# A change to a kernel

A Trainium2 kernel in raw Bass. Each change is traced through the code before it is run; then its result is given, and at the end why.

## The inputs

From the reference program:

~~~python
kernel_name = 'mk_recurrent_d1_jaxref_r8_101bc4'
_drawn_inputs = setup_inputs
def setup_inputs(seed: int=0):
    np.random.seed(seed)
    _w = jnp.asarray
    def _L0_attn_setup():
        import math
        import jax, jax.numpy as jnp
        import numpy as np
        B, N, D, H = (8, 128, 256, 16)
        d = D // H
        key = jax.random.key(seed)
        ks = jax.random.split(key, 4)
        scale = 1.0 / math.sqrt(D)
        x = jax.random.normal(ks[0], (B, N, D), dtype=jnp.float32)
        Wq = jax.random.normal(ks[1], (D, D), dtype=jnp.float32) * scale
        Wk = jax.random.normal(ks[2], (D, D), dtype=jnp.float32) * scale
        Wv = jax.random.normal(ks[3], (D, D), dtype=jnp.float32) * scale
        bq = jnp.zeros((D,), dtype=jnp.float32)
        bk = jnp.zeros((D,), dtype=jnp.float32)
        bv = jnp.zeros((D,), dtype=jnp.float32)
        return {'x': x, 'Wq': Wq, 'bq': bq, 'Wk': Wk, 'bk': bk, 'Wv': Wv, 'bv': bv}
    _L0_attn_in = _L0_attn_setup()
    def _L0_ffn_setup():
        import jax, jax.numpy as jnp
        import numpy as np
        E, H, I = (8, 256, 512)
        TOP_K = 1
        B, S = (1, 256)
        key = jax.random.key(seed)
        ks = jax.random.split(key, 7)
        std = 0.02
        return {'hidden_states': jax.random.normal(ks[0], (B, S, H), dtype=jnp.float32), 'router_w': jax.random.normal(ks[1], (E, H), dtype=jnp.float32) * std, 'gate_up_proj': jax.random.normal(ks[2], (E, H, 2 * I), dtype=jnp.float32) * std, 'down_proj': jax.random.normal(ks[3], (E, I, H), dtype=jnp.float32) * std, 'shared_gate_w': jax.random.normal(ks[4], (H, I), dtype=jnp.float32) * std, 'shared_up_w': jax.random.normal(ks[5], (H, I), dtype=jnp.float32) * std, 'shared_down_w': jax.random.normal(ks[6], (I, H), dtype=jnp.float32) * std}
    _L0_ffn_in = _L0_ffn_setup()
    _d = {'L0_attn_x': _L0_attn_in['x'], 'L0_attn_Wq': _L0_attn_in['Wq'], 'L0_attn_bq': _L0_attn_in['bq'], 'L0_attn_Wk': _L0_attn_in['Wk'], 'L0_attn_bk': _L0_attn_in['bk'], 'L0_attn_Wv': _L0_attn_in['Wv'], 'L0_attn_bv': _L0_attn_in['bv'], 'L0_ffn_router_w': _L0_ffn_in['router_w'], 'L0_ffn_gate_up_proj': _L0_ffn_in['gate_up_proj'], 'L0_ffn_down_proj': _L0_ffn_in['down_proj'], 'L0_ffn_shared_gate_w': _L0_ffn_in['shared_gate_w'], 'L0_ffn_shared_up_w': _L0_ffn_in['shared_up_w'], 'L0_ffn_shared_down_w': _L0_ffn_in['shared_down_w']}
    _x0 = _d['L0_attn_x']
    _d['L0_attn_x'] = jax.random.normal(jax.random.fold_in(jax.random.key(seed), 1), (16, 256, 256), dtype=_x0.dtype)
    del _x0
    return _d
def setup_inputs(seed=0):
    import zlib
    import numpy as np
    out = dict(_drawn_inputs(seed))
    spreads = {'L0_attn_bq': (0.0, 0.8), 'L0_attn_bk': (0.0, 0.8), 'L0_attn_bv': (0.0, 0.8)}
    factors = {'L0_attn_Wq': 8.0,
     'L0_attn_Wk': 8.0,
     'L0_attn_Wv': 8.0,
     'L0_ffn_router_w': 8.0,
     'L0_ffn_gate_up_proj': 8.0,
     'L0_ffn_down_proj': 8.0,
     'L0_ffn_shared_gate_w': 4.722,
     'L0_ffn_shared_up_w': 4.683,
     'L0_ffn_shared_down_w': 4.657}
    for name, (base, spread) in spreads.items():
        noise = np.random.default_rng([zlib.crc32(name.encode()), seed]).standard_normal(out[name].shape)
        drawn = base * np.exp(spread * noise) if base else spread * noise
        out[name] = jnp.asarray(drawn.astype(out[name].dtype))
    for name, factor in factors.items():
        out[name] = (out[name] * factor).astype(out[name].dtype)
    return out
~~~

## The kernel

This version passes the check below. Parts that the changes do not touch are left out, as marked.

~~~python
from contextlib import ExitStack
import concourse.bass as bass
from concourse import mybir
F32, F32R, I32 = mybir.dt.float32, mybir.dt.float32r, mybir.dt.int32
ACT = mybir.ActivationFunctionType
ALU = mybir.AluOpType
AX = mybir.AxisListType
P = 128
B, N, D, H = 16, 256, 256, 16
DH = D // H
T = B * N
TT = T // P
KD = D // P
E, F = 8, 512
KF = F // P
SLOTS = TT + E - 1
UH = 8
UNITS = B * H // UH
UW = UH * N
RING = 4
EPS = 1e-5
# ... lines 22 to 28 stand in the diff
        eng.wait_ge(sem, value)
def build(nc, x, wq, wk, wv, bq, bk, bv, rw, wgu, wdn, wsg, wsu, wsd, out):
    ctx = ExitStack()
    with ctx:
        at = [16512]
        def sb(name, shape, dt=F32):
            n = 4
            for k in shape[1:]:
                n *= k
            t = nc.alloc_sbuf_tensor_at(name, shape, dt, offset=at[0])
            at[0] += (n + 31) // 32 * 32
            assert at[0] <= SBUF_END, (name, at[0])
            return t
        def sem(name):
            return ctx.enter_context(nc.semaphore(name))
        xn_d = nc.dram_tensor("xn_d", [T, D], F32, kind="Internal").ap()
        xs_d = nc.dram_tensor("xs_d", [SLOTS * P, D], F32, kind="Internal").ap()
# ... lines 46 to 54 left out
        SG = late[:, 0:KD * 2 * F].rearrange("p (k f) -> p k f", k=KD)
        SD = late[:, KD * 2 * F:].rearrange("p (k f) -> p k f", k=KF)
        PT = late[:, 0:2048].rearrange("p (k c) -> p k c", k=2)
        xst = late[:, 2048:3072].rearrange("p (s j c) -> p s j c", s=2, j=2)
        wg_at = at[0]
        WG = sb("WG", [P, E, KD, 2 * F])
        WD = sb("WD", [P, E, KF, D])
# ... lines 62 to 70 stand in the diff
        var = sb("var", [P, TT])
        root = sb("root", [P, TT])
        rstd = sb("rstd", [P, TT])
        tmp = sb("tmp", [P, TT])
        lg = sb("lg", [P, TT, E])
        oh = sb("oh", [P, TT, E])
        em8 = sb("em8", [P, TT, E])
# ... lines 78 to 84 left out
        before = sb("before", [P, P])
# ... lines 86 to 93 left out
        QP = [sb(f"QP{w}", [P, UW], F32R) for w in range(RING)]
        KP = [sb(f"KP{w}", [P, UW], F32R) for w in range(RING)]
# ... lines 96 to 98 left out
        V = sb("V", [P, 2, 2, H, 2 * DH])
        WQKV = sb("WQKV", [P, 3, KD, D])
        RW = sb("RW", [P, KD, E])
# ... lines 102 to 121 left out
        o1 = sb("o1", [P, 2, D])
        ob = sb("ob", [P, 2, D])
        idx3 = sb("idx3", [P, 2], I32)
        ps = ctx.enter_context(nc.psum_tensor("ps", [P, 8, 512], F32))
        SA = [ps[:, 2 * a:2 * a + 2, :].rearrange("p b (h k) -> p (b h) k", k=N) for a in range(2)]
        ST, PV, MISC = 4, 6, 7
        x_in = [sem(f"x_in{c}") for c in range(4)]
# ... lines 129 to 135 stand in the diff
        pads_set = sem("pads_set")
        xst_in, xa_in = [sem(f"xst_in{p}") for p in range(2)], [sem(f"xa_in{p}") for p in range(2)]
        xt_ready, xt_copied = sem("xt_ready"), sem("xt_copied")
        qk_ready, qk_hi, qk_lo = sem("qk_ready"), sem("qk_hi"), sem("qk_lo")
        qk_out = [sem(f"qk_out{w}") for w in range(RING)]
        packed = [sem(f"packed{w}") for w in range(RING)]
        v_ready, v_copied = sem("v_ready"), sem("v_copied")
        s_ready, s_reduced = sem("s_ready"), sem("s_reduced")
        mt_ready, m_hi, m_lo = sem("mt_ready"), sem("m_hi"), sem("m_lo")
        m_in = [sem(f"m_in{w}") for w in range(RING)]
        st_ready, exp_done, pv_done, o_copied = sem("st_ready"), sem("exp_done"), sem("pv_done"), sem("o_copied")
        ot_ready, inv_done, normed, s_added, s_out = (sem("ot_ready"), sem("inv_done"), sem("normed"), sem("s_added"),
                                                      sem("s_out"))
        xr_ready, scattered = sem("xr_ready"), [sem(f"scattered{j}") for j in range(2)]
        wg_in, sh_in = sem("wg_in"), sem("sh_in")
        xin_in = [sem(f"xin_in{p}") for p in range(2)]
        xf_ready, xf_copied = sem("xf_ready"), sem("xf_copied")
        gate_ready, up_ready, silu_done, h_done = sem("gate_ready"), sem("up_ready"), sem("silu_done"), sem("h_done")
        ht_ready, ht_copied, y_ready, y_copied = sem("ht_ready"), sem("ht_copied"), sem("y_ready"), sem("y_copied")
        y_out = [sem(f"y_out{p}") for p in range(2)]
        idx_set = sem("idx_set")
        batches_sent, tiles_fetched = sem("batches_sent"), sem("tiles_fetched")
        r_in, fin_in = [sem(f"r_in{p}") for p in range(2)], [sem(f"fin_in{p}") for p in range(2)]
# ... lines 159 to 172 stand in the diff
        def exists(i, w, ahead):
            return not isinstance(i, int) or RING * i + w + ahead < UNITS
        def slot_use(i, w):
# ... lines 176 to 202 stand in the diff
            return (h, 0) if p else (h - 1, 1)
        def shared_use(h, p):
            return h - ((SLOTS + 1 - p) // 2 - 1)
        @block.sync
        def _(sp):
            xv = x.rearrange("(t p) c -> p t c", p=P)
            for c in range(4):
                sp.dma_start(x_all[:, 8 * c:8 * c + 8, :], xv[:, 8 * c:8 * c + 8, :]).then_inc(x_in[c], 16)
            for a, w in enumerate((wq, wk, wv)):
                sp.dma_start(WQKV[:, a, :, :], w.rearrange("(k p) c -> p k c", p=P)).then_inc(const_in, 16)
            sp.dma_start(RW[:, :, :], rw.rearrange("(k p) e -> p k e", p=P)).then_inc(const_in, 16)
# ... lines 214 to 228 stand in the diff
            def store_qk(i, w):
                s, _ = slot_use(i, w)
                sp.wait_ge(qk_hi, count(i, w, 1, 1))
                sp.wait_ge(qk_lo, count(i, w, 1, 1))
                sp.dma_start(qk_d[bass.ds(count(i, w), 1), :, :, :, :].rearrange("u a l p t -> p (u a l) t"),
                             stag[:, :, :, :].rearrange("p a l t -> p (a l) t").bitcast(F32)).then_inc(qk_out[s], 16)
# ... lines 235 to 247 left out
            def max_rows(i, w):
                s, _ = slot_use(i, w)
                sp.wait_ge(m_hi, count(i, w, 1, 1))
                sp.wait_ge(m_lo, count(i, w, 1, 1))
                for l in range(2):
                    sp.dma_start(QP[s][MROW + l:MROW + l + 1, :].bitcast(F32).rearrange("o (r q) -> o r q", q=P),
                                 mm[:, l, :].bitcast(F32)).then_inc(m_in[s], 16)
            for b in range(2):
# ... lines 256 to 273 stand in the diff
                    wait(sp, s_added, count(i, w, 1, 0))
                    if not (isinstance(i, int) and RING * i + w == 0):
# ... lines 276 to 283 stand in the diff
            def body(i):
# ... lines 285 to 309 stand in the diff
                    sp.dma_start(sl[:, p, :], s_d[bass.ds(row, P), :]).then_inc(fin_in[p], 16)
                    sp.dma_start(xl[:, p, :], x[bass.ds(row, P), :]).then_inc(fin_in[p], 16)
                if last == "routed":
                    sp.wait_ge(y_copied, q)
                    sp.dma_start(ys_d[bass.ds(q * P - P, P), :], yb[:, p1, :]).then_inc(y_out[p1], 16)
                if last == "shared":
                    sp.wait_ge(o_done, q - FIRST_SHARED)
                    sp.dma_start(out[bass.ds(q * P - (1 + FIRST_SHARED) * P, P), :], ob[:, p1, :])\
                      .then_inc(o_out[p1], 16)
            turn.engine = sp
            turns(turn)
            for p in range(2):
                sp.wait_ge(o_out[p], 16 * TT // 2)
# ... lines 323 to 329 stand in the diff
            g.iota(em8i[:, :, :], pattern=[[0, TT], [1, E]], base=-E, channel_multiplier=0).then_inc(pool_const, 1)
            g.iota(steps_i[:, :, :], pattern=[[0, E], [P, TT]], base=0, channel_multiplier=0).then_inc(pool_const, 1)
            g.iota(slot_i[:, :, :], pattern=[[1, SLOTS + 1], [0, E]], base=0, channel_multiplier=0)\
             .then_inc(pool_const, 1)
# ... lines 334 to 342 left out
            pool.wait_ge(pads_set, 2 * RING)
            g.memset(V[:, :, :, :, DH:DH + 1].rearrange("p a b h c -> p (a b h) c"), 1.0).then_inc(pads_set, 1)
            pool.wait_ge(pads_set, 2 * RING + 1)
            for w in range(RING):
# ... lines 347 to 357 stand in the diff
                for j in range(2):
                    wait(pool, scattered[j], b * 16)
                    g.tensor_copy(idx2[:, j:j + 1], dest[:, bass.ds(b * 2 + j, 1)]).then_inc(xr_ready, 1)
                    g.tensor_tensor(xr[:, j, :], xa[:, par, j, :],
                                    score[:, bass.ds(b * 2 + j, 1)].to_broadcast([P, D]), ALU.mult).then_inc(xr_ready, 1)
# ... lines 363 to 367 left out
            def add_xn(i, w):
                m, par = w % 2, (w // 2) % 2
                pool.wait_ge(normed, count(i, w, 1, 1))
                cols = slice(P * m, P * m + P)
                g.tensor_tensor(sst[:, :, cols], sst[:, :, cols], xa[:, par, :, cols], ALU.add).then_inc(s_added, 1)
            def body(i):
                for w in range(RING):
                    if w % 2 == 0:
# ... lines 376 to 384 stand in the diff
                        for k in range(2):
                            pool.wait_ge(y_out[k], 16 * ((SLOTS + 1 - k) // 2))
                    pool.wait_ge(y_copied, q - 1)
                    g.tensor_copy(idx3[:, p:p + 1], dest[:, bass.ds(q - FIRST_SHARED, 1)]).then_inc(idx_set, 1)
                    pool.wait_ge(idx_set, q - (FIRST_SHARED - 1))
                    pool.sem_inc(tiles_fetched, 1)
                    g.indirect_dma_start(out=rb[:, p, :], out_offset=None, in_=ys_d,
                                         in_offset=bass.IndirectOffsetOnAxis(ap=idx3[:, p:p + 1], axis=0))\
                     .then_inc(r_in[p], 16)
                if last == "shared":
                    use = shared_use(h1, p1)
                    pool.wait_ge(z_silu, q - FIRST_SHARED)
                    pool.wait_ge(fin_in[p1], use * 32)
                    g.tensor_tensor(o1[:, p1, :], gz[:, p1, :], sl[:, p1, :], ALU.mult).then_inc(gated, 1)
                    pool.wait_ge(gated, q - FIRST_SHARED)
                    wait(pool, o_out[p1], use * 16 - 16)
                    g.tensor_tensor(ob[:, p1, :], o1[:, p1, :], xl[:, p1, :], ALU.add).then_inc(o_done, 1)
            turn.engine = pool
            turns(turn)
        @block.scalar
        def _(act):
            a_ = nc.scalar
# ... lines 407 to 418 stand in the diff
                act.wait_ge(xt_ready, b + 1)
                a_.activation(xT[:, par, :, :].rearrange("p k c -> p (k c)"), ps[:, MISC, :], ACT.Copy)\
                  .then_inc(xt_copied, 1)
            def hi_parts(i, w):
                act.wait_ge(qk_ready, count(i, w, 1, 1))
                if not (isinstance(i, int) and RING * i + w == 0):
                    s, use = slot_use(i, w - 1) if w % RING else (RING - 1, i + w // RING)
                    act.wait_ge(qk_out[s], use * 16)
                for a in range(2):
                    ins = a_.activation(stag[:, a, 0, :], ps[:, MISC, a * N:(a + 1) * N], ACT.Identity,
                                        bias=bqk[:, a, w % 2:w % 2 + 1])
                ins.then_inc(qk_hi, 1)
            def max_hi(i, w):
# ... lines 432 to 435 left out
                a_.mul(mm[:, 0, :], ps[0:16, MISC, 0:P], -1.0).then_inc(m_hi, 1)
            act.wait_ge(const_in, 16 * 7)
            xt_copy(0, 0)
            hi_parts(0, 0)
            hi_parts(0, 1)
# ... lines 441 to 446 stand in the diff
                act.wait_ge(st_ready, count(i, w, 8, c + 1))
                if hp == 0:
                    wait(act, pv_done, count(i, w, 4, 2 * gr + kt - 1))
                a_.activation(PT[:, kt, hp * 512:hp * 512 + 512], ps[:, ST + c % 2, :], ACT.Exp,
                              scale=DH ** -0.5).then_inc(exp_done, 1)
            def o_copy(i, w, gr):
                act.wait_ge(pv_done, count(i, w, 4, 2 * gr + 2))
# ... lines 454 to 459 stand in the diff
                    max_hi(i, w + 1)
# ... lines 461 to 472 stand in the diff
                    step(i, w)
            pairs(act, body)
            def xf_copy(h, p):
                q = q_of(h, p)
                act.wait_ge(xf_ready, q + 1)
                wait(act, up_ready, q - 1)
# ... lines 479 to 485 stand in the diff
                    wait(act, h_done, q - 1)
                    a_.activation(sgb[:, p, :], ps[:, 2 * p, :], ACT.Silu).then_inc(silu_done, 1)
                if nxt:
                    xf_copy(*((h, 1) if p == 0 else (h + 1, 0)))
                if last == "shared":
                    act.wait_ge(y_copied, q)
                    a_.activation(gz[:, p1, :], yb[:, p1, :], ACT.Silu).then_inc(z_silu, 1)
# ... lines 493 to 495 left out
        def _(dve):
# ... lines 497 to 502 left out
            for c in range(4):
                dve.wait_ge(x_in[c], 16)
                for t in range(8 * c, 8 * c + 8):
                    ins = v.bn_stats(stats[:, t, :], x_all[:, t, :])
            chain(ins)
            for t in range(TT):
                ins = v.bn_aggr(mv[:, t, :], stats[:, t, :])
            chain(ins)
            v.tensor_copy(mean[:, :], mv[:, :, 0])
            v.tensor_scalar(var[:, :], mv[:, :, 1], EPS, None, ALU.add).then_inc(var_done, 1)
            dve.wait_ge(root_done, 1)
            chain(v.reciprocal(rstd[:, :], root[:, :]))
            chain(v.tensor_tensor(tmp[:, :], rstd[:, :], rstd[:, :], ALU.mult))
            chain(v.tensor_tensor(tmp[:, :], tmp[:, :], var[:, :], ALU.mult))
# ... lines 517 to 529 stand in the diff
            v.tensor_copy(slot_f[:, :, :], slot_i[:, :, :])
            dve.wait_ge(lg_ready, TT)
            chain(v.tensor_copy(lg[:, :, :].rearrange("p t e -> p (t e)"), ps[:, MISC, 0:TT * E]))
            chain(v.reduce_max(tmp[:, :], lg[:, :, :], AX.X))
# ... lines 534 to 546 left out
            for e in range(E):
                ins = v.tensor_tensor_scan(incl[:, :, e], lg[:, :, 0], cand[:, :, e], 0.0, ALU.mult, ALU.add)
# ... lines 549 to 568 left out
            def lo_parts(i, w):
                dve.wait_ge(qk_hi, count(i, w, 1, 1))
                for a in range(2):
                    ins = v.scalar_tensor_tensor(stag[:, a, 1, :], ps[:, MISC, a * N:(a + 1) * N],
                                                 bqk[:, a, w % 2:w % 2 + 1], stag[:, a, 0, :].bitcast(F32),
                                                 ALU.add, ALU.subtract)
                ins.then_inc(qk_lo, 1)
            def v_copy(n_done, par, j):
                dve.wait_ge(v_ready, n_done)
                v.tensor_tensor(V[:, par, j, :, 0:DH], ps[:, MISC, 0:D].rearrange("p (h d) -> p h d", d=DH),
                                bvb[:, :].rearrange("p (h d) -> p h d", d=DH), ALU.add).then_inc(v_copied, 1)
            def reduce_chunk(i, w, a):
                j, gr = a // 2, a % 2
                dve.wait_ge(s_ready, count(i, w, 4, a + 1))
                v.reduce_max(mx[:, w % 2, 4 * gr:4 * gr + 4, j], SA[a % 2], AX.X).then_inc(s_reduced, 1)
# ... lines 584 to 587 left out
            def norm(i, w):
# ... lines 589 to 596 left out
                for gr in range(2):
                    col = P * (w % 2) + 4 * DH * gr
                    ins = v.tensor_tensor(sst[:, :, col:col + 4 * DH].rearrange("p j (h d) -> p j h d", d=DH),
                                          o[:, gr, :, :, 0:DH], inv[:, gr, :, :, :].to_broadcast([P, 2, 4, DH]), ALU.mult)
                ins.then_inc(normed, 1)
            lo_parts(0, 0)
            lo_parts(0, 1)
            dve.wait_ge(pads_set, 3 * RING + 1)
            v_copy(1, 0, 0)
# ... lines 606 to 638 stand in the diff
                    wait(dve, y_ready, q - 2)
                    v.tensor_copy(hTs[:, p1, :, :].rearrange("p k c -> p (k c)"), ps[:, 4, :]).then_inc(ht_copied, 1)
                if kind:
                    dve.wait_ge(silu_done, q + 1)
                    dve.wait_ge(up_ready, q + 1)
                    wait(dve, ht_ready, q - 1)
# ... lines 645 to 661 left out
        def _(pe):
            mmul = nc.tensor.matmul
            pe.wait_ge(pool_const, 8)
            pe.wait_ge(const_in, 16 * 7)
            def transpose(dst, src):
# ... lines 667 to 692 stand in the diff
            mmul(ps[:, ST + 1, 0:TT * E], ones[:, :], hot, start=True, stop=True).then_inc(rank_ready, 1)
            pe.wait_ge(routed, 1)
            def xt(b, par, nth):
                pe.wait_ge(xst_in[par], nth * 16)
                for j in range(2):
                    for k in range(KD):
                        ins = transpose(ps[:, MISC, k * N + j * P:k * N + (j + 1) * P],
                                        xst[:, par, j, k * P:(k + 1) * P])
                ins.then_inc(xt_ready, 1)
            def qk(i, w, par):
                m = w % 2
                for a in range(2):
                    for k in range(KD):
                        ins = mmul(ps[:, MISC, a * N:(a + 1) * N], WQKV[:, a, k, m * P:(m + 1) * P], xT[:, par, k, :],
                                   start=(k == 0), stop=(k == KD - 1))
                ins.then_inc(qk_ready, 1)
            def v_tile(par, j):
                for k in range(KD):
                    ins = mmul(ps[:, MISC, 0:D], xT[:, par, k, j * P:(j + 1) * P], WQKV[:, 2, k, :],
                               start=(k == 0), stop=(k == KD - 1))
                ins.then_inc(v_ready, 1)
            def scores(i, w, a):
                s, use = slot_use(i, w)
                j, gr = a // 2, a % 2
                if a == 0:
                    pe.wait_ge(packed[s], use * 64)
                wait(pe, s_reduced, count(i, w, 4, a - 1))
                for h in range(4):
                    c = (4 * gr + h) * N
                    ins = mmul(SA[a % 2][:, h, :], QP[s][0:SPLIT_ROWS, c + j * P:c + (j + 1) * P],
                               KP[s][0:SPLIT_ROWS, c:c + N], start=True, stop=True)
                ins.then_inc(s_ready, 1)
# ... lines 725 to 727 left out
            def scores_t(i, w, c):
                s, use = slot_use(i, w)
                gr, kt, hp = c // 4, c // 2 % 2, c % 2
                if c == 0:
                    pe.wait_ge(m_in[s], use * 32)
                wait(pe, exp_done, count(i, w, 8, c - 1))
                for h in range(2):
                    col = (4 * gr + 2 * hp + h) * N
                    ins = mmul(ps[:, ST + c % 2, h * N:(h + 1) * N], KP[s][:, col + kt * P:col + (kt + 1) * P],
                               QP[s][:, col:col + N], start=True, stop=True)
                ins.then_inc(st_ready, 1)
            def weighted(i, w, gr, kt):
                pe.wait_ge(exp_done, count(i, w, 8, 4 * gr + 2 * kt + 2))
                if kt == 0:
                    wait(pe, o_copied, count(i, w, 2, gr))
                for h in range(4):
                    head = UH * (w % 2) + 4 * gr + h
                    ins = mmul(ps[32 * h:32 * h + 32, PV, 0:N], V[:, (w // 2) % 2, kt, head, :],
                               PT[:, kt, h * N:(h + 1) * N], start=(kt == 0), stop=(kt == 1),
                               tile_position=(0, 32 * h))
                ins.then_inc(pv_done, 1)
            def out_t(i, w):
                pe.wait_ge(o_copied, count(i, w, 2, 2))
                for gr in range(2):
                    for j in range(2):
                        c = (2 * gr + j) * P
                        ins = transpose(ps[:, MISC, c:c + P], OTs[:, gr, j * P:(j + 1) * P])
# ... lines 755 to 761 left out
            v_tile(0, 0)
            pe.wait_ge(v_copied, 1)
            v_tile(0, 1)
            pe.wait_ge(v_copied, 2)
            xt(1, 1, 1)
            pe.wait_ge(xt_copied, 2)
# ... lines 768 to 776 stand in the diff
            def step(i, w):
                m, par = w % 2, w // 2
                first = isinstance(i, int) and RING * i + w == 0
                ahead = exists(i, w, 2)
                if ahead:
# ... lines 782 to 797 stand in the diff
                        pe.wait_ge(m_lo, 1)
                    else:
                        pe.wait_ge(normed, count(i, w, 1, 0))
# ... lines 801 to 826 stand in the diff
            pairs(pe, body)
            pe.wait_ge(normed, UNITS - 1)
            out_t(PAIRS, -1)
            def xf(h, p):
                q = q_of(h, p)
                pe.wait_ge(xin_in[p], h * 16 + 16)
                wait(pe, xf_copied, q)
                for k in range(KD):
                    ins = transpose(ps[:, 5, k * P:(k + 1) * P], xin[:, p, k * P:(k + 1) * P])
                ins.then_inc(xf_ready, 1)
            pe.wait_ge(exp_done, 8 * UNITS)
            xf(0, 0)
# ... lines 839 to 845 stand in the diff
                        ws = SG[:, k, half * F:(half + 1) * F] if kind == "shared" else \
                            WG[:, bass.ds(e_now, 1), k, half * F:(half + 1) * F]
                        ins = mmul(ps[:, 2 * p + half, :], xTf[:, p, k, :], ws, start=(k == 0), stop=(k == KD - 1))
                    ins.then_inc(done, 1)
                if kind == "shared" and isinstance(q, int) and q == FIRST_SHARED:
                    pe.wait_ge(sh_in, 3 * 16)
# ... lines 852 to 857 left out
                if last:
                    pe.wait_ge(h_done, q)
                    wait(pe, ht_copied, q - 1)
                    for k in range(KF):
                        ins = transpose(ps[:, 4, k * P:(k + 1) * P], hb[:, p1, k * P:(k + 1) * P])
# ... lines 863 to 904 left out
~~~

## The check

Each version is built for the chip and then run in the instruction-level simulator with its race detector on. The run must end, and the outputs must be finite and agree with the reference within bounds. A version can fail by a data race, a semaphore race, a deadlock, NaN or inf, wrong values, a read of memory that it has not written, or a refusal by the build. The simulator fills memory that was never written with NaN and refuses most reads of bytes that still belong to an earlier tile. The race detector takes semaphore waits and drains, with what follows from them, as order. Queue order serves between TensorE's matmuls and transposes, except in the row-tile case below; on another engine it does not order a compute instruction's write after an earlier compute instruction's read, whatever the distance. It also counts as data races, when nothing orders them, two engines on one PSUM bank and 32-partition quadrant, reads included; two matmuls from different row tiles of one tiling mode into one bank and quadrant; and two Pool instructions in which different Q7 cores both read or both write the same 16 partitions, the cores being counted from each operand's start partition. A wait on an engine's compute instruction covers its earlier compute instructions. Most reads of SBUF or PSUM bytes last written under another tensor's name are refused, padding included.

## Change 1, to the kernel above

~~~diff
--- before.py
+++ after.py
@@ -22,7 +22,9 @@
 SPLIT_ROWS = 3 * DH
 MROW = 64
 PAIRS = B // 2
-ZT = 4
+ZT = 3
+AHEAD = 5
+GT = 8
 SBUF_END = 229344
 def wait(eng, sem, value):
     if not isinstance(value, int) or value > 0:
@@ -62,9 +64,9 @@
         stage_at = at[0]
         at[0] = wg_at
         x_all = sb("x_all", [P, TT, D])
-        xnr = sb("xnr", [P, 4, D])
+        xnr = sb("xnr", [P, GT, D])
         xT0 = sb("xT0", [P, 4, KD, P])
-        zero = sb("zero", [P, D])
+        zero = sb("zero", [P, ZT, D])
         stats = sb("stats", [P, TT, 6])
         mv = sb("mv", [P, TT, 2])
         mean = sb("mean", [P, TT])
@@ -129,7 +131,7 @@
         const_in = sem("const_in")
         zero_set, zero_out = sem("zero_set"), sem("zero_out")
         pool_const, link, var_done, root_done = sem("pool_const"), sem("link"), sem("var_done"), sem("root_done")
-        xn_ready, xn_out = sem("xn_ready"), sem("xn_out")
+        xn_ready, xn_out = sem("xn_ready"), [sem(f"xn_out{h}") for h in range(2)]
         tr_ready, tr_copied, lg_ready = sem("tr_ready"), sem("tr_copied"), sem("lg_ready")
         oh_ready, rank_ready, neg_max, exp_max, routed = (sem("oh_ready"), sem("rank_ready"), sem("neg_max"),
                                                           sem("exp_max"), sem("routed"))
@@ -159,14 +161,15 @@
         z_silu, gated, o_done = sem("z_silu"), sem("gated"), sem("o_done")
         o_out = [sem(f"o_out{p}") for p in range(2)]
         block = ctx.enter_context(nc.Block())
-        def tiles4(eng, body):
+        def groups(eng, body):
             body(0)
-            with eng.Fori(1, TT // 4) as i:
+            with eng.Fori(1, TT // GT) as i:
                 body(i)
         def pairs(eng, body):
             body(0)
-            with eng.Fori(1, PAIRS - 1) as i:
+            with eng.Fori(1, PAIRS - 2) as i:
                 body(i)
+            body(PAIRS - 2)
             body(PAIRS - 1)
         def count(i, w, per=1, extra=0):
             return i * (RING * per) + (w * per + extra)
@@ -176,27 +179,21 @@
             return w % RING, i + (w // RING + 1)
         FIRST_SHARED, TURNS = SLOTS, SLOTS + TT
         def turns(body):
-            def flat(q, kind, last, nxt):
-                body(q // 2, q % 2, kind, last, nxt)
-            R, S = "routed", "shared"
-            flat(0, R, None, R)
-            flat(1, R, R, R)
-            flat(2, R, R, R)
-            with body.engine.Fori(1, (SLOTS - 2) // 2) as i:
-                body(i, 1, R, R, R)
-                body(i + 1, 0, R, R, R)
-            for q in range(3 + 2 * ((SLOTS - 2) // 2 - 1), SLOTS - 1):
-                flat(q, R, R, R)
-            flat(SLOTS - 1, R, R, S)
-            flat(SLOTS, S, R, S)
-            flat(SLOTS + 1, S, S, S)
-            flat(SLOTS + 2, S, S, S)
-            h0 = (SLOTS + 3) // 2
-            with body.engine.Fori(h0, h0 + (TT - 4) // 2) as i:
-                body(i, 0, S, S, S)
-                body(i, 1, S, S, S)
-            flat(TURNS - 1, S, S, None)
-            flat(TURNS, None, S, None)
+            def kind(q):
+                return "routed" if 0 <= q < FIRST_SHARED else "shared" if FIRST_SHARED <= q < TURNS else None
+            def flat(q0, q1):
+                for q in range(q0, q1):
+                    body(q // 2, q % 2, kind(q), kind(q - 1), kind(q + 1), kind(q + 2))
+            def loop(q0, q1):
+                same = (kind(q0),) * 4
+                with body.engine.Fori(q0 // 2, q0 // 2 + (q1 - q0) // 2) as i:
+                    body(i, q0 % 2, *same)
+                    body(i + q0 % 2, 1 - q0 % 2, *same)
+            flat(0, 3)
+            loop(3, SLOTS - 2)
+            flat(SLOTS - 2, SLOTS + 3)
+            loop(SLOTS + 3, TURNS - 2)
+            flat(TURNS - 2, TURNS + 1)
         def q_of(h, p):
             return h * 2 + p
         def before_turn(h, p):
@@ -214,15 +211,15 @@
             for a, w in enumerate((bq, bk)):
                 sp.dma_start(bqk[:, a, :], w).then_inc(const_in, 16)
             sp.dma_start(bvb[:, :], bv.broadcast_to([P, D])).then_inc(const_in, 16)
-            sp.wait_ge(zero_set, 1)
-            for s in range(SLOTS):
-                sp.dma_start(xs_d[s * P:(s + 1) * P, :], zero[:, :]).then_inc(zero_out, 16)
             def store_xn(i):
-                sp.wait_ge(xn_ready, i * 4 + 4)
-                sp.dma_start(xn_d[bass.ds(i * (4 * P), 4 * P), :].rearrange("(t p) c -> p t c", p=P),
-                             xnr[:, :, :]).then_inc(xn_out, 16)
-            tiles4(sp, store_xn)
-            sp.wait_ge(xn_out, 16 * (TT // 4))
+                for hf in range(2):
+                    sp.wait_ge(xn_ready, i * GT + (hf + 1) * GT // 2)
+                    sp.dma_start(xn_d[bass.ds(i * (GT * P) + hf * P * GT // 2, P * GT // 2), :]
+                                 .rearrange("(t p) c -> p t c", p=P),
+                                 xnr[:, hf * GT // 2:(hf + 1) * GT // 2, :]).then_inc(xn_out[hf], 16)
+            groups(sp, store_xn)
+            for hf in range(2):
+                sp.wait_ge(xn_out[hf], 16 * (TT // GT))
             def rows(b, parity, dst, done):
                 sp.dma_start(dst[:, parity, :, :], xn_d[bass.ds(b * N, N), :].rearrange("(j p) c -> p j c", p=P))\
                   .then_inc(done[parity], 16)
@@ -256,18 +253,26 @@
                 rows(b, b, xst, xst_in)
             rows(0, 0, xa, xa_in)
             sp.wait_ge(pads_set, 2 * RING)
-            for w in range(RING):
+            sp.wait_ge(xt_ready, 1)
+            rows(2, 0, xst, xst_in)
+            for w in range(AHEAD):
                 store_qk(0, w)
                 if w < 3:
                     pack(0, w)
+                if w == 2:
+                    for s in range(SLOTS // ZT):
+                        sp.dma_start(xs_d[s * ZT * P:(s + 1) * ZT * P, :].rearrange("(t p) c -> p t c", p=P),
+                                     zero[:, :, :]).then_inc(zero_out, 16)
             max_rows(0, 0)
             def step(i, w):
                 m, b = w % 2, i * 2 + w // 2
-                if m == 0 and exists(i, w, 4):
-                    sp.wait_ge(xt_ready, b + 1)
-                    rows(b + 2, w // 2, xst, xst_in)
                 if exists(i, w, 3):
                     pack(i, w + 3)
+                if m == 0 and exists(i, w, 6):
+                    sp.wait_ge(xt_ready, b + 2)
+                    rows(b + 3, (w // 2 + 1) % 2, xst, xst_in)
+                if exists(i, w, 4) and not (isinstance(i, int) and RING * i + w == 0):
+                    store_qk(i, w + 4)
                 if exists(i, w, 1):
                     max_rows(i, w + 1)
                 if m == 0:
@@ -276,8 +281,6 @@
                         store_s(b - 1)
                     if exists(i, w, 2):
                         rows(b + 1, (w // 2 + 1) % 2, xa, xa_in)
-                if exists(i, w, 4):
-                    store_qk(i, w + 4)
             def store_s(b):
                 sp.dma_start(s_d[bass.ds(b * N, N), :].rearrange("(j p) c -> p j c", p=P), sst[:, :, :])\
                   .then_inc(s_out, 16)
@@ -285,25 +288,27 @@
                 for w in range(RING):
                     step(i, w)
             pairs(sp, body)
-            sp.wait_ge(s_added, UNITS)
-            store_s(B - 1)
-            sp.wait_ge(pv_done, 4 * UNITS)
-            for h, w in enumerate((wsg, wsu)):
-                sp.dma_start(SG[:, :, h * F:(h + 1) * F], w.rearrange("(k p) f -> p k f", p=P)).then_inc(sh_in, 16)
-            sp.dma_start(SD[:, :, :], wsd.rearrange("(k p) c -> p k c", p=P)).then_inc(sh_in, 16)
             for j in range(2):
                 sp.wait_ge(scattered[j], 16 * B)
-            sp.wait_ge(s_out, 16 * B)
             def load_in(h, p, kind):
                 row = q_of(h, p) * P if kind == "routed" else q_of(h, p) * P - FIRST_SHARED * P
                 src = xs_d if kind == "routed" else xn_d
                 sp.dma_start(xin[:, p, :], src[bass.ds(row, P), :]).then_inc(xin_in[p], 16)
+            sp.wait_ge(s_reduced, 4 * UNITS)
+            sp.wait_ge(pv_done, 4 * UNITS)
             load_in(0, 0, "routed")
-            def turn(h, p, kind, last, nxt):
+            load_in(0, 1, "routed")
+            sp.wait_ge(s_added, UNITS)
+            store_s(B - 1)
+            for h, w in enumerate((wsg, wsu)):
+                sp.dma_start(SG[:, :, h * F:(h + 1) * F], w.rearrange("(k p) f -> p k f", p=P)).then_inc(sh_in, 16)
+            sp.dma_start(SD[:, :, :], wsd.rearrange("(k p) c -> p k c", p=P)).then_inc(sh_in, 16)
+            sp.wait_ge(s_out, 16 * B)
+            def turn(h, p, kind, last, nxt, after):
                 q, (h1, p1) = q_of(h, p), before_turn(h, p)
-                if nxt:
-                    wait(sp, xf_ready, q)
-                    load_in(*((h, 1) if p == 0 else (h + 1, 0)), nxt)
+                if after:
+                    sp.wait_ge(xf_ready, q + 1)
+                    load_in(h + 1, p, after)
                 if kind == "shared":
                     row = q * P - FIRST_SHARED * P
                     wait(sp, o_done, q - (FIRST_SHARED + 1))
@@ -323,7 +328,7 @@
         @block.gpsimd
         def _(pool):
             g = nc.gpsimd
-            g.memset(zero[:, :], 0.0).then_inc(zero_set, 1)
+            g.memset(zero[:, :, :], 0.0).then_inc(zero_set, 1)
             g.memset(ident[:, :], 0.0).then_inc(pool_const, 1)
             g.memset(before[:, :], 1.0).then_inc(pool_const, 1)
             g.memset(ones[:, :], 1.0).then_inc(pool_const, 1)
@@ -347,11 +352,14 @@
                 g.memset(KP[w][MROW:MROW + 2, :].bitcast(F32), 1.0).then_inc(pads_set, 1)
             pool.wait_ge(pads_set, 3 * RING + 1)
             pool.wait_ge(routed, 1)
-            pool.wait_ge(xn_out, 16 * (TT // 4))
-            pool.wait_ge(zero_out, 16 * SLOTS)
-            for e in range(E):
-                pool.dma_start(WG[:, e, :, :], wgu[e].rearrange("(k p) f -> p k f", p=P)).then_inc(wg_in, 16)
-                pool.dma_start(WD[:, e, :, :], wdn[e].rearrange("(k p) c -> p k c", p=P)).then_inc(wg_in, 16)
+            for hf in range(2):
+                pool.wait_ge(xn_out[hf], 16 * (TT // GT))
+            pool.wait_ge(zero_out, 16 * SLOTS // ZT)
+            def load_expert(e):
+                pool.dma_start(WG[:, bass.ds(e, 1), :, :], wgu[bass.ds(e, 1)].rearrange("o (k p) f -> p (o k) f", p=P))\
+                    .then_inc(wg_in, 16)
+                pool.dma_start(WD[:, bass.ds(e, 1), :, :], wdn[bass.ds(e, 1)].rearrange("o (k p) c -> p (o k) c", p=P))\
+                    .then_inc(wg_in, 16)
             def scatter(i, w):
                 b, par = i * 2 + w // 2, (w // 2) % 2
                 pool.wait_ge(xa_in[par], i * 16 + 16)
@@ -376,9 +384,11 @@
                         scatter(i, w)
                     if not (isinstance(i, int) and i == 0 and w == 0):
                         add_xn(i, w - 1)
+                    if w == 1:
+                        load_expert(i)
             pairs(pool, body)
             add_xn(PAIRS, -1)
-            def turn(h, p, kind, last, nxt):
+            def turn(h, p, kind, last, nxt, after):
                 q, (h1, p1) = q_of(h, p), before_turn(h, p)
                 if kind == "shared":
                     if isinstance(q, int) and q == FIRST_SHARED:
@@ -407,12 +417,12 @@
             act.wait_ge(var_done, 1)
             a_.activation(root[:, :], var[:, :], ACT.Sqrt).then_inc(root_done, 1)
             def copy_t(i):
-                for j in range(4):
-                    act.wait_ge(tr_ready, i * 4 + j + 1)
-                    wait(act, lg_ready, i * 4 + j - 3)
-                    a_.activation(xT0[:, j, :, :].rearrange("p k c -> p (k c)"), ps[:, j, 0:N], ACT.Copy)\
+                for j in range(GT):
+                    act.wait_ge(tr_ready, i * GT + j + 1)
+                    wait(act, lg_ready, i * GT + j - 3)
+                    a_.activation(xT0[:, j % 4, :, :].rearrange("p k c -> p (k c)"), ps[:, j % 4, 0:N], ACT.Copy)\
                       .then_inc(tr_copied, 1)
-            tiles4(act, copy_t)
+            groups(act, copy_t)
             act.wait_ge(neg_max, 1)
             a_.activation(score[:, :], tmp[:, :], ACT.Exp, scale=-1.0).then_inc(exp_max, 1)
             def xt_copy(b, par):
@@ -441,6 +451,8 @@
             xt_copy(1, 1)
             hi_parts(0, 2)
             hi_parts(0, 3)
+            xt_copy(2, 0)
+            hi_parts(0, 4)
             max_hi(0, 0)
             def exps(i, w, c):
                 gr, kt, hp = c // 4, c // 2 % 2, c % 2
@@ -454,6 +466,8 @@
                 wait(act, ot_ready, count(i, w, 1, 0))
                 a_.activation(OTs[:, gr, :], ps[:, PV, 0:N], ACT.Copy).then_inc(o_copied, 1)
             def step(i, w):
+                if exists(i, w, 4) and not (isinstance(i, int) and RING * i + w == 0):
+                    hi_parts(i, w + 4)
                 for c in range(4):
                     exps(i, w, c)
                 if exists(i, w, 1):
@@ -461,12 +475,10 @@
                 exps(i, w, 4)
                 exps(i, w, 5)
                 o_copy(i, w, 0)
-                if w % 2 == 0 and exists(i, w, 4):
-                    xt_copy(i * 2 + (w // 2 + 2), w // 2)
                 exps(i, w, 6)
                 exps(i, w, 7)
-                if exists(i, w, 4):
-                    hi_parts(i, w + 4)
+                if w % 2 == 1 and exists(i, w, 5):
+                    xt_copy(i * 2 + (w // 2 + 3), (w // 2 + 1) % 2)
                 o_copy(i, w, 1)
             def body(i):
                 for w in range(RING):
@@ -479,7 +491,7 @@
                 a_.activation(xTf[:, p, :, :].rearrange("p k c -> p (k c)"), ps[:, 5, 0:D], ACT.Copy)\
                   .then_inc(xf_copied, 1)
             xf_copy(0, 0)
-            def turn(h, p, kind, last, nxt):
+            def turn(h, p, kind, last, nxt, after):
                 q, (h1, p1) = q_of(h, p), before_turn(h, p)
                 if kind:
                     act.wait_ge(gate_ready, q + 1)
@@ -517,13 +529,14 @@
             chain(v.tensor_scalar(tmp[:, :], tmp[:, :], -0.5, 1.5, ALU.mult, ALU.add))
             chain(v.tensor_tensor(rstd[:, :], rstd[:, :], tmp[:, :], ALU.mult))
             def normalise(i):
-                for j in range(4):
-                    wait(dve, tr_ready, i * 4 + j - 3)
-                    if j == 0:
-                        wait(dve, xn_out, i * 16)
-                    v.tensor_scalar(xnr[:, j, :], x_all[:, bass.ds(i * 4 + j, 1), :], mean[:, bass.ds(i * 4 + j, 1)],
-                                    rstd[:, bass.ds(i * 4 + j, 1)], ALU.subtract, ALU.mult).then_inc(xn_ready, 1)
-            tiles4(dve, normalise)
+                for j in range(GT):
+                    t = i * GT + j
+                    wait(dve, tr_ready, t - (GT - 1))
+                    if j % (GT // 2) == 0:
+                        wait(dve, xn_out[2 * j // GT], i * 16)
+                    v.tensor_scalar(xnr[:, j, :], x_all[:, bass.ds(t, 1), :], mean[:, bass.ds(t, 1)],
+                                    rstd[:, bass.ds(t, 1)], ALU.subtract, ALU.mult).then_inc(xn_ready, 1)
+            groups(dve, normalise)
             dve.wait_ge(pool_const, 8)
             v.tensor_copy(em8[:, :, :], em8i[:, :, :])
             v.tensor_copy(steps[:, :, :], steps_i[:, :, :])
@@ -606,33 +619,35 @@
             v_copy(2, 0, 1)
             lo_parts(0, 2)
             lo_parts(0, 3)
+            lo_parts(0, 4)
             for a in range(4):
                 reduce_chunk(0, 0, a)
             max_lo(0, 0)
             for a in range(4):
                 reduce_chunk(0, 1, a)
             def step(i, w):
-                if exists(i, w, 2):
+                first = isinstance(i, int) and RING * i + w == 0
+                ahead = exists(i, w, 2)
+                if ahead:
                     reduce_chunk(i, w + 2, 0)
-                if not (isinstance(i, int) and RING * i + w == 0):
+                if exists(i, w, 4) and not first:
+                    lo_parts(i, w + 4)
+                if ahead:
+                    reduce_chunk(i, w + 2, 1)
+                if not first:
                     norm(i, w - 1)
-                if exists(i, w, 2):
-                    reduce_chunk(i, w + 2, 1)
                 if exists(i, w, 1):
                     max_lo(i, w + 1)
-                if exists(i, w, 2):
+                if ahead:
                     reduce_chunk(i, w + 2, 2)
-                if exists(i, w, 4):
-                    lo_parts(i, w + 4)
-                if exists(i, w, 2):
+                    v_copy(count(i, w, 1, 3), (w // 2 + 1) % 2, w % 2)
                     reduce_chunk(i, w + 2, 3)
-                    v_copy(count(i, w, 1, 3), (w // 2 + 1) % 2, w % 2)
             def body(i):
                 for w in range(RING):
                     step(i, w)
             pairs(dve, body)
             norm(PAIRS, -1)
-            def turn(h, p, kind, last, nxt):
+            def turn(h, p, kind, last, nxt, after):
                 q, (h1, p1) = q_of(h, p), before_turn(h, p)
                 if last:
                     dve.wait_ge(ht_ready, q)
@@ -667,26 +682,25 @@
                 return nc.tensor.transpose(dst, src, ident[:, :])
             def logits(i):
                 def tr(j):
-                    pe.wait_ge(xn_ready, i * 4 + j + 1)
-                    wait(pe, tr_copied, i * 4 + j - 3)
+                    pe.wait_ge(xn_ready, i * GT + j + 1)
+                    wait(pe, tr_copied, i * GT + j - 3)
                     for k in range(KD):
-                        ins = transpose(ps[:, j, k * P:(k + 1) * P], xnr[:, j, k * P:(k + 1) * P])
+                        ins = transpose(ps[:, j % 4, k * P:(k + 1) * P], xnr[:, j, k * P:(k + 1) * P])
                     ins.then_inc(tr_ready, 1)
                 def lo(j):
-                    pe.wait_ge(tr_copied, i * 4 + j + 1)
+                    pe.wait_ge(tr_copied, i * GT + j + 1)
                     for k in range(KD):
-                        ins = mmul(ps[:, MISC, bass.ds((i * 4 + j) * E, E)], xT0[:, j, k, :], RW[:, k, :],
+                        ins = mmul(ps[:, MISC, bass.ds((i * GT + j) * E, E)], xT0[:, j % 4, k, :], RW[:, k, :],
                                    start=(k == 0), stop=(k == KD - 1))
                     ins.then_inc(lg_ready, 1)
                 tr(0)
                 tr(1)
-                lo(0)
-                tr(2)
-                lo(1)
-                tr(3)
-                lo(2)
-                lo(3)
-            tiles4(pe, logits)
+                for j in range(2, GT):
+                    tr(j)
+                    lo(j - 2)
+                lo(GT - 2)
+                lo(GT - 1)
+            groups(pe, logits)
             pe.wait_ge(oh_ready, 1)
             hot = oh[:, :, :].rearrange("p t e -> p (t e)")
             mmul(ps[:, ST, 0:TT * E], before[:, :], hot, start=True, stop=True)
@@ -768,9 +782,13 @@
             qk(0, 2, 1)
             pe.wait_ge(qk_lo, 3)
             qk(0, 3, 1)
+            pe.wait_ge(qk_lo, 4)
+            xt(2, 0, 2)
+            pe.wait_ge(xt_copied, 3)
+            qk(0, 4, 0)
             for a in range(4):
                 scores(0, 0, a)
-            pe.wait_ge(qk_lo, 4)
+            pe.wait_ge(qk_lo, 5)
             max_t(0, 0)
             for a in range(4):
                 scores(0, 1, a)
@@ -782,16 +800,18 @@
                     scores(i, w + 2, 0)
                 scores_t(i, w, 0)
                 scores_t(i, w, 1)
+                if ahead:
+                    scores(i, w + 2, 1)
+                scores_t(i, w, 2)
+                scores_t(i, w, 3)
                 if not first:
-                    if exists(i, w, 1):
+                    if exists(i, w, 4):
+                        pe.wait_ge(qk_lo, count(i, w, 1, 5))
+                    elif exists(i, w, 1):
                         pe.wait_ge(v_copied, count(i, w, 1, 2))
                     else:
                         pe.wait_ge(m_lo, count(i, w, 1, 1))
                     out_t(i, w - 1)
-                scores_t(i, w, 2)
-                scores_t(i, w, 3)
-                if ahead:
-                    scores(i, w + 2, 1)
                 weighted(i, w, 0, 0)
                 if exists(i, w, 1):
                     if first:
@@ -801,26 +821,26 @@
                     max_t(i, w + 1)
                 scores_t(i, w, 4)
                 scores_t(i, w, 5)
+                if ahead:
+                    scores(i, w + 2, 2)
                 weighted(i, w, 0, 1)
                 if ahead:
-                    scores(i, w + 2, 2)
-                if exists(i, w, 1):
                     pe.wait_ge(m_lo, count(i, w, 1, 2))
-                if m == 0 and exists(i, w, 4):
-                    xt(None, par, i + 2)
+                    v_tile(1 - par, m)
                 scores_t(i, w, 6)
                 scores_t(i, w, 7)
-                weighted(i, w, 1, 0)
-                if exists(i, w, 4):
-                    if m == 0:
-                        pe.wait_ge(xt_copied, i * 2 + (par + 3))
-                    qk(i, w + 4, par)
                 if ahead:
                     scores(i, w + 2, 3)
-                    if exists(i, w, 4):
-                        pe.wait_ge(qk_lo, count(i, w, 1, 5))
-                    v_tile(1 - par, m)
+                weighted(i, w, 1, 0)
+                if exists(i, w, 5):
+                    pe.wait_ge(v_copied, count(i, w, 1, 3))
+                    if m == 1:
+                        xt(None, 1 - par, i + 2 + par)
                 weighted(i, w, 1, 1)
+                if exists(i, w, 5):
+                    if m == 1:
+                        pe.wait_ge(xt_copied, i * 2 + (par + 4))
+                    qk(i, w + 5, par if m == 0 else 1 - par)
             def body(i):
                 for w in range(RING):
                     step(i, w)
@@ -839,7 +859,7 @@
             pe.wait_ge(wg_in, 2 * 16 * E)
             pe.wait_ge(s_reduced, 4 * UNITS)
             pe.wait_ge(normed, UNITS)
-            def turn(h, p, kind, last, nxt):
+            def turn(h, p, kind, last, nxt, after):
                 q, (h1, p1) = q_of(h, p), before_turn(h, p)
                 def gate_up(half, done):
                     for k in range(KD):
~~~

### Trace

1. Hunks in order, without judgement.
- Constants: `ZT = 3`, `AHEAD = 5`, `GT = 8`.
- Early SBUF: `xnr` grows to 8 tiles and `zero` to 3 tiles, over the WG region.
- `xn_out` becomes two semaphores.
- `tiles4` becomes `groups`. `pairs` peels `PAIRS - 2`.
- `turns` is rewritten with `flat`/`loop` and a sixth argument, `after`.
- SP: zero stores move after pack 2, the `zero_set` wait goes, `store_xn` runs in halves, qk stores run five ahead, and `load_in` runs two ahead.
- Pool: larger zero memset, and `load_expert(i)` inside the loop.
- ACT: `copy_t` by 8, `hi_parts` at the step's head, `xt_copy` on odd w.
- DVE: `normalise` by 8, `lo_parts` earlier, `v_copy` before chunk 3.
- PE: `logits` by 8, `qk(w+5)`, and a new MISC (bank 7) order.
- All turn bodies take `after`.

2. Front end: do the rings of eight hold? TT = 16·256/128 = 32, so `groups` runs i = 0..3.
- `normalise` tile t waits `tr_ready >= t-7`, so tile t-8 has left `xnr[j]`. For j = 4, `xn_out[2 * j // GT]` is `xn_out[1]`, the matching half.
- PE and ACT reuse `j % 4`. `tr_copied >= t-3` and `lg_ready >= t-3` each cover tile t-4.
- `store_xn` rows for i = 3, hf = 1 are 3072+512 to 4096, the end of `xn_d`.

These lines close the rings.

3. Zero stores: what orders `zero` now that `sp.wait_ge(zero_set, 1)` is gone? Its memset is Pool's first listed instruction. PE waits `pool_const` 8 before any transpose, and SP waits `xt_ready` 1 before these stores. That chain covers the memset. SLOTS = 39, so there are 13 DMAs and 13·16 = 208 = `16 * SLOTS // ZT`. Pool waits that count before writing WG over `zero`. Pool has issued its listed pads memsets before that wait, so the printed lines show no circular wait. The inside of `pack` is left out.

4. `load_expert`: e = i runs 0..7 over `pairs` (0, loop 1..5, 6, 7). That is 16 DMAs and 256 counts, equal to `2 * 16 * E`. The destination shape keeps a unit dimension that the source folds. `max_rows` likewise sends `[16, 128]` into a view of `[1, 16, 128]`, which the builder takes, so the element order is the matter here, and it agrees.

5. MISC at step (0,1), then a middle step. The order on bank 7 is: qk(5) from step 0, `hi_parts(5)`, `lo_parts(5)`, PE wait `qk_lo >= 6`, `out_t(0)`, `max_t(2)`, wait `m_lo >= 3`, `v_tile(1,1)`, wait `v_copied >= 4`, `xt` of batch 3, wait `xt_copied >= 4`, qk(6).
- `lo_parts` waits `qk_hi`, so ACT and DVE do not read the bank together.
- The waits between `out_t` and `max_t` are partly left out.
- At w = 3, `xt` has parity 0 and nth = i+3, and batches 0, 2, 4 give 3 at i = 0.
- `qk(w+5)` parity gives batches 2, 3, 3, 4 for w = 0..3.

The printed counts agree.

6. Is `xT[1]` overwritten early? `xt_copy(3, 1)` follows `xt_ready` 4. That PE transpose comes after `v_tile(1,1)` and after qk(2), qk(3), which are the last readers of batch 1. At the tail, i = 6 is a Python integer, so `exists(6, 3, 5)` is 32 < 32, false. The symbolic trips stop at i = 5, where 20+3+6 = 29. The peeling closes this.

7. SP order in the steps: `store_qk(w+4)` needs `qk_lo` of that unit, whose qk was issued in step w-1. `pack(w+3)` needs a store from step w-1. In the prologue, store 4 needs `xt(2)`, whose rows are issued just before. No wait points forward.

8. `load_in(0, ...)` now precedes `s_added`. Whether `xin` shares bytes with something still live depends on lines 102-121, which are left out. The printed waits `s_reduced` and `pv_done` cover PE's reads of QP, KP, V and PT.

9. The rewritten `turns`: does it visit every q? FIRST_SHARED = 39 and TURNS = 39+32 = 71.
- `flat(0, 3)`: 0, 1, 2.
- `loop(3, 37)`: length 34, i = 1..17, bodies 2i+1 and 2i+2, so 3..36.
- `flat(37, 42)`: 37..41.
- `loop(42, 69)`: length 27, and `(q1 - q0) // 2` is 13. So i = 21..33, bodies 2i and 2i+1, giving 42..67.
- `flat(69, 72)`: 69, 70, 71.

Turn 68 is in no range. The old loop, `Fori(h0, h0 + (TT - 4) // 2)` with h0 = 21, ran i = 21..34 and covered 42..69. The old code had no gap.

10. What does the missing turn do? All five engines use the same `turns`, so all skip 68, but thresholds come from q.
- SP: `load_in` of tile 70 belongs to turn 68 (`h + 1, p` = 35, 0). It is never issued. `xf(35, 0)` waits `xin_in[0] >= 576`, while the loads 0, 2, ..., 68 give 35·16 = 560.
- ACT at turn 69: `act.wait_ge(gate_ready, q + 1)` needs 70. PE's turns 0..67 give 68, and its turn 69 could give at most 69.
- PE at turn 69, with `last` shared: `pe.wait_ge(h_done, q)` needs 69. DVE has given 68.
- DVE at turn 69: `dve.wait_ge(ht_ready, q)` needs 69. Turns 1..67 gave 67, and PE increments it only after `h_done`.

So PE waits on DVE and DVE on PE, and no later increment is reachable. Pool's `z_silu >= 30` and SP's `o_done >= 29` also lack their increments: only 28 have been made after turn 67. SP's final `o_out` wait is never met.

11. Could the left-out lines repair it? The printed ACT, PE and DVE waits suffice for the block. An additional turn 68 would have to come from inside `turns`, which is printed whole.

12. Weighing: the attention reordering closes where visible, with the `xin` overlay unseen. The skipped turn 68 is certain on every schedule and stops all engines at turn 69. Forecast: the run does not end, and a deadlock is reported.

Verdict before the run: it deadlocks (chance of passing: 2 in 100).

### Result

The version deadlocked.

~~~text
DeadlockException: Deadlock detected!
simulate(): machine quiescent with 6 timeline(s) still parked — deadlock:
  Core 0: ACT waits for PE, PE waits for ACT.
  The program has branches, so an instruction said to be still to come may never run.
  Core 0: ACT is stuck at I-2047 (EventSemaphore, just before kernel.py:499): gate_ready (Sem169) is 68 and must be >= 70. PE I-5542 (Matmult, kernel.py:868) would add 1, but comes 2 instructions after I-5540, where PE is stuck; 1 more instruction would add to it.
  Core 0: PE is stuck at I-5540 (EventSemaphore, just before kernel.py:868): xf_copied (Sem168) is 69 and must be >= 70. ACT I-2051 (Activation, kernel.py:491) would add 1, but comes 3 instructions after I-2047, where ACT is stuck.
  Core 0: PL is stuck at I-1131 (TensorCopy, kernel.py:398): y_copied (Sem176) is 67 and must be >= 68. DVE I-2943 (TensorTensor, kernel.py:673) would add 1, but comes 5 instructions after I-2934, where DVE is stuck; 2 more instructions would add to it.
  Core 0: DVE is stuck at I-2934 (EventSemaphore, just before kernel.py:655): ht_ready (Sem173) is 67 and must be >= 69. PE I-5548 (Matmult, kernel.py:682) would add 1, but comes 7 instructions after I-5540, where PE is stuck; 2 more instructions would add to it.
  Core 0: SP is stuck at I-738 (DMACopy, kernel.py:315): o_done (Sem188) is 28 and must be >= 29. PL I-1142 (TensorTensor, kernel.py:411) would add 1, but comes 7 instructions after I-1131, where PL is stuck; 2 more instructions would add to it.
~~~

## Trying a fix

Steps 9 and 10 found it: `loop(SLOTS + 3, TURNS - 2)` drops turn 68. Hence ACT's `gate_ready` stands at 68 of 70, PE's `xf_copied` at 69 of 70, and DVE's `ht_ready` at 67 of 69. A repair can give the loop an even span and list turn 68.

~~~diff
--- before.py
+++ after.py
@@ -193,6 +193,6 @@
             loop(3, SLOTS - 2)
             flat(SLOTS - 2, SLOTS + 3)
-            loop(SLOTS + 3, TURNS - 2)
-            flat(TURNS - 2, TURNS + 1)
+            loop(SLOTS + 3, TURNS - 3)
+            flat(TURNS - 3, TURNS + 1)
         def q_of(h, p):
             return h * 2 + p
~~~

The loop now spans 42 to 68, 26 turns in 13 trips, and `flat(68, 72)` adds 68 to 71, so every turn occurs once. Turn 68 issues `load_in` of tile 70 and supplies the missing increments on every engine. The first loop, 3 to 36, was already even. Kinds at the seams are computed per turn. What remains is a fault that the stop hid, such as a race or a wrong value around the earlier `load_in` and the partly unseen overlays. Chance of passing: 86 in 100.

The patched version passed the check.

The run confirms that visiting turn 68 is enough for the run to end and the values to agree; the patched version was not run on a chip. The patch cures the fault and adds no order: 68 becomes a peeled turn, and no wait or overlap of the change is given up. The leftover turn of an odd range could also be mended inside `loop`, whose `(q1 - q0) // 2` still floors silently.

## Why change 1 failed

The deciding rule, from the code, is that a loop of two turns per trip needs an even range, or the odd turn must be listed apart. Before the change the trip count `(TT - 4) // 2` was exact and the peeled turns resumed where the loop ended. The unmet waits are unsatisfiable, which the Trainium skill's page on debugging hangs lists as a cause of hangs, so a chip would hang too (not run).

The trace in hindsight. The forecast was right, by the real cause, and step 9 decided it. One statement in step 10 is false: "So PE waits on DVE and DVE on PE". PE parks earlier, on `xf_copied`, because the copy of tile 69 was turn 68's work; the message's cycle is ACT and PE, and DVE only waits on PE. Likewise Pool parks on `y_copied` before it reaches `z_silu`. The step's counts hold. Step 8 rested on left-out lines for `xin`, and steps 3 and 5 in part; the patched version keeps those lines and passes, so under this check the doubts are settled.

To carry over. When a turn schedule is split anew into peeled turns and a loop of two turns per trip, list every turn number at both ends and check that the loop's length is even or that its odd turn is peeled, because a floored trip count otherwise drops a turn on which absolute semaphore counts depend.
